# A change to a kernel

A Trainium2 kernel in Tile. Each change is traced through the code before it is run; then its result is given, and at the end why.

## The inputs

The reference program's inputs, by name, type and shape:

~~~text
x: float32 [16, 1024, 64]
adj: int32 [1024, 1024]
L0_gnn_W: float32 [64, 64]
L0_gnn_a: float32 [128, 1]
L1_gnn_w0: float32 [1, 1]
L1_gnn_b0: float32 [1]
L1_gnn_wa: float32 [64]
L1_gnn_ba: float32 [64]
L2_gnn_W: float32 [64, 64]
L2_gnn_a: float32 [128, 1]
L3_gnn_Wh: float32 [4, 64, 64]
L3_gnn_bh: float32 [4, 64]
L3_gnn_Wo: float32 [64, 256]
L3_gnn_bo: float32 [64]
L3_gnn_gamma: float32 [64]
L3_gnn_beta: float32 [64]
~~~

## The kernel

This version passes the check below.

~~~python
from contextlib import ExitStack
import concourse.bass as bass
import concourse.tile as tile
from concourse import bass_isa, mybir
from concourse.masks import make_identity
from concourse._compat import with_exitstack
F32 = mybir.dt.float32
BF16 = mybir.dt.bfloat16
F32R = mybir.dt.float32r
I32 = mybir.dt.int32
AF = mybir.ActivationFunctionType
ALU = mybir.AluOpType
AX = mybir.AxisListType
P = 128
FLT_MAX = 3.4028234e38
LN_EPS = 1e-5
ALPHA = 0.2
INV_SQRT2 = 0.7071067811865476
HEADROOM = 60.0
BIG = 2.0**53
PLAG = 3
@with_exitstack
def kernel_body(
    ctx: ExitStack,
    tc: tile.TileContext,
    x: bass.AP,
    adj: bass.AP,
    L0_W: bass.AP,
    L0_a: bass.AP,
    L1_w0: bass.AP,
    L1_b0: bass.AP,
    L1_wa: bass.AP,
    L1_ba: bass.AP,
    L2_W: bass.AP,
    L2_a: bass.AP,
    L3_Wh: bass.AP,
    L3_bh: bass.AP,
    L3_Wo: bass.AP,
    L3_bo: bass.AP,
    L3_gamma: bass.AP,
    L3_beta: bass.AP,
    out: bass.AP,
):
    nc = tc.nc
    B, N, D = x.shape
    C = N // P
    H = L3_Wh.shape[0]
    HD = H * D
    NP = HD // P
    GB = 4
    NG = B // GB
    HALF = N // 2
    CH = C // 2
    const = ctx.enter_context(tc.tile_pool(name="const", bufs=1))
    small = ctx.enter_context(tc.tile_pool(name="small", bufs=4))
    dram = ctx.enter_context(tc.tile_pool(name="rows", bufs=4, space=bass.MemoryType.DRAM))
    PSUM = bass.MemoryType.PSUM
    early = ExitStack()
    xpool = early.enter_context(tc.tile_pool(name="x", bufs=1))
    xg = []
    for g in range(NG):
        t = xpool.tile([P, C, GB, D], F32, tag=f"x{g}", name=f"x{g}")
        xg.append(t)
    def xb(b):
        return xg[b // GB][:, :, b % GB, :]
    def load_x(b):
        nc.scalar.dma_start(xb(b), x[b].rearrange("(p c) d -> p c d", c=C))
    ident = const.tile([P, P], F32, tag="ident", name="ident")
    make_identity(nc, ident)
    identb = const.tile([P, P], BF16, tag="identb", name="identb")
    nc.vector.tensor_copy(identb, ident)
    identr = const.tile([P, P], F32R, tag="identr", name="identr")
    nc.vector.tensor_copy(identr, ident)
    ones = const.tile([P, P], F32, tag="ones", name="ones")
    nc.vector.memset(ones, 1.0)
    ones2 = const.tile([2, P], F32R, tag="ones2", name="ones2")
    nc.vector.tensor_copy(ones2, ones[:2])
    neg_half = {}
    for n in ((C,), (C, 2)):
        t = const.tile([P, *n], F32, tag=f"neg_half{len(n)}", name=f"neg_half{len(n)}")
        nc.vector.memset(t, -0.5)
        neg_half[n] = t
    headroom = const.tile([P, 1], F32, tag="headroom", name="headroom")
    nc.vector.memset(headroom, HEADROOM)
    def row_bc(ap, n, name):
        t = const.tile([P, n], F32, tag=name, name=name)
        nc.scalar.dma_start(t, ap.partition_broadcast(P))
        return t
    def bc_last(ap, n):
        return ap.unsqueeze(2).to_broadcast([P, ap.shape[1], n])
    def bc_mid(ap, n):
        return ap.unsqueeze(1).to_broadcast([P, n, ap.shape[1]])
    def normalized(y, dst, n, sq):
        def bc(t):
            return t.unsqueeze(len(n) + 1).to_broadcast([P, *n, D])
        st = small.tile([P, *n], F32, tag="ln_sum", name="ln_sum")
        nc.vector.tensor_reduce(st, y, AX.X, ALU.add)
        mean = small.tile([P, *n], F32, tag="ln_mean", name="ln_mean")
        nc.vector.tensor_scalar(mean, st, 1.0 / D, None, ALU.mult)
        nc.gpsimd.tensor_tensor(y, y, bc(mean), ALU.subtract)
        nc.scalar.activation(sq, y, AF.Square)
        vs = small.tile([P, *n], F32, tag="ln_vs", name="ln_vs")
        nc.vector.tensor_reduce(vs, sq, AX.X, ALU.add)
        ve = small.tile([P, *n], F32, tag="ln_ve", name="ln_ve")
        nc.vector.tensor_scalar(ve, vs, 1.0 / D, LN_EPS, ALU.mult, ALU.add)
        rstd = small.tile([P, *n], F32, tag="ln_rstd", name="ln_rstd")
        nc.gpsimd.tensor_tensor(rstd, ve, neg_half[n], ALU.pow)
        nc.gpsimd.tensor_tensor(dst, y, bc(rstd), ALU.mult)
    def leaky(dst, v):
        nc.vector.scalar_tensor_tensor(dst, v, ALPHA, v, ALU.mult, ALU.max)
    masks = [const.tile([P, N], BF16, tag=f"mask{c}", name=f"mask{c}") for c in range(C)]
    empty = const.tile([P, C], F32, tag="empty", name="empty")
    cap = const.tile([P, C], F32, tag="cap", name="cap")
    def pair_features(pool, ps, p):
        pt = ps.tile([P, N], F32, tag="o", name=f"pxT_{p}")
        for c in range(C):
            xs = xg[2 * p // GB][:, c, 2 * p % GB : 2 * p % GB + 2, :].rearrange("p b d -> p (b d)")
            nc.tensor.transpose(pt[:, c * P : (c + 1) * P], xs, ident)
        xT = pool.tile([P, N], F32, tag="xT", name=f"xT_{p}")
        nc.scalar.copy(xT, pt)
        return xT
    E = D + 3
    def gat_weights(pool, ps, W, a, name):
        w = pool.tile([P, 2, E], F32, tag="w", name=f"{name}_w", bufs=1)
        nc.vector.memset(w, 0.0)
        w2 = pool.tile([P, 2, P], F32, tag="w2", name=f"{name}_w2", bufs=1)
        nc.vector.memset(w2, 0.0)
        a_sb = pool.tile([D, 2], F32, tag="a", name=f"{name}_a", bufs=1)
        nc.scalar.dma_start(a_sb, a.rearrange("(t o) u -> o (t u)", o=D))
        wT = pool.tile([D, 2, D], F32, tag="wT", name=f"{name}_wT", bufs=1)
        for i in range(2):
            nc.scalar.dma_start(w[i * D : (i + 1) * D, i, :D], W)
        pt = ps.tile([P, HALF], F32, tag="m", name=f"{name}_pt")
        nc.tensor.transpose(pt[:D, :D], w[:D, 0, :D], ident[:D, :D])
        for i in range(2):
            nc.vector.tensor_copy(wT[:, i, :], pt[:D, :D])
        pa = ps.tile([P, HALF], F32, tag="m", name=f"{name}_pa")
        nc.tensor.matmul(pa[:, :2], wT.rearrange("p i d -> p (i d)"), a_sb, start=True, stop=True)
        wa = pool.tile([P, 2], F32, tag="wa", name=f"{name}_wa", bufs=1)
        nc.vector.tensor_copy(wa, pa[:, :2])
        for i in range(2):
            rows = slice(i * D, (i + 1) * D)
            nc.vector.tensor_copy(w[rows, i, D + 1 :], wa[rows])
            nc.vector.tensor_scalar(w2[rows, i, :], ones[rows, :], wa[rows, 1:2], None, ALU.mult)
        return w, w2
    def gat_layer(pool, ps, W, a, MT, name, to=None):
        w, w2 = gat_weights(pool, ps, W, a, name)
        junk = pool.tile([P, N], BF16, tag="junk", name=f"{name}_junk", bufs=1)
        pairs, st = {}, {}
        def prepare(p):
            xT = pair_features(pool, ps, p)
            hw = pool.tile([P, C, 2, E], F32, tag="hw", name=f"hw_{name}_{p}", bufs=3)
            for c0 in range(0, C, 3):
                n = min(3, C - c0)
                ph = ps.tile([P, HALF], F32, tag="m", name="ph")
                for j in range(n):
                    nc.tensor.matmul(
                        ph[:, j * 2 * E : (j + 1) * 2 * E], xT[:, (c0 + j) * P : (c0 + j + 1) * P],
                        w.rearrange("p i e -> p (i e)"), start=True, stop=True,
                    )
                nc.scalar.copy(
                    hw[:, c0 : c0 + n].rearrange("p c i e -> p (c i e)"), ph[:, : n * 2 * E]
                )
            nc.gpsimd.memset(hw[:, :, :, D : D + 1], 1.0)
            s2s = small.tile([P, C, 2], F32, tag="s2s", name=f"s2s_{name}_{p}")
            nc.vector.tensor_scalar(s2s, hw[:, :, :, D + 2], ALPHA, None, ALU.mult)
            pairs[p] = (xT, hw, s2s)
        def s2_rows(b):
            xT = pairs[b // 2][0]
            pk = ps.tile([P, N], F32, tag="s2", name=f"s2_{name}_{b}")
            for h in range(2):
                cols = slice(h * HALF, (h + 1) * HALF)
                nc.tensor.matmul(pk[:, cols], w2[:, b % 2, :], xT[:, cols], start=True, stop=True)
            mx = small.tile([P, C], F32, tag="mx", name=f"mx_{name}_{b}")
            st[b] = dict(s2=pk, mx=mx)
        def top(b, ic):
            nc.vector.tensor_tensor_reduce(
                out=junk, in0=st[b]["s2"], in1=masks[ic], scale=1.0, scalar=-FLT_MAX,
                op0=ALU.add, op1=ALU.max, accum_out=st[b]["mx"][:, ic : ic + 1],
            )
        def shifts(b):
            s1 = pairs[b // 2][1][:, :, b % 2, D + 1]
            m = small.tile([P, C], F32, tag="m", name="m")
            nc.vector.tensor_tensor(m, s1, st[b]["mx"], ALU.add)
            leaky(m, m)
            nc.vector.tensor_tensor(m, m, cap, ALU.min)
            u = small.tile([P, C], F32, tag="u", name="u")
            nc.vector.tensor_tensor(u, s1, m, ALU.subtract)
            cat = small.tile([P, 3, C], F32, tag="cat", name="cat")
            nc.vector.tensor_copy(cat[:, 0, :].bitcast(F32R), u)
            nc.vector.tensor_tensor(cat[:, 1, :], u, cat[:, 0, :], ALU.subtract)
            nc.vector.scalar_tensor_tensor(cat[:, 2, :], s1, ALPHA, m, ALU.mult, ALU.subtract)
            pt = ps.tile([P, HALF], F32, tag="m", name="pcat")
            nc.tensor.transpose(pt[: 3 * C, :P], cat.rearrange("p t c -> p (t c)"), ident)
            ct = pool.tile([3 * C, P], F32, tag="ct", name="ct")
            nc.vector.tensor_copy(ct, pt[: 3 * C, :P])
            rows = dram.tile([3, N], F32, tag="rows", name=f"rows_{name}_{b}")
            nc.sync.dma_start(rows.rearrange("t (c q) -> (t c) q", q=P), ct)
            u2 = pool.tile([2, N], F32R, tag="u2", name="u2")
            nc.sync.dma_start(u2.bitcast(F32), rows[:2])
            v = pool.tile([P, N], F32, tag="v", name="v")
            nc.sync.dma_start(v, rows[2].partition_broadcast(P))
            st[b].update(u2=u2, v=v)
        def u_rows(b):
            pu = ps.tile([P, N], F32, tag="u", name=f"u_{name}_{b}")
            for h in range(2):
                cols = slice(h * HALF, (h + 1) * HALF)
                nc.tensor.matmul(pu[:, cols], ones2, st[b]["u2"][:, cols], start=True, stop=True)
            st[b]["u"] = pu
        def tile_exp(b, k):
            _, hw, s2s = pairs[b // 2]
            i = b % 2
            q = pool.tile([P, N], F32, tag="q", name="q", bufs=3)
            nc.scalar.activation(q, st[b]["v"], AF.Identity, bias=s2s[:, k, i : i + 1])
            e = pool.tile([P, N], F32, tag="e", name="e", bufs=5)
            nc.vector.scalar_tensor_tensor(
                e, st[b]["u"], hw[:, k, i, D + 2 : D + 3], q, ALU.add, ALU.max
            )
            nc.gpsimd.tensor_tensor(e, e, MT[:, k, :], ALU.add)
            nc.scalar.activation(e, e, AF.Exp)
            return e
        def product(b, k, e):
            hw = pairs[b // 2][1]
            if k == 0:
                st[b]["o"] = ps.tile([P, N], F32, tag="o", name=f"o_{name}_{b}")
            for h in range(2):
                cols = slice(h * HALF, (h + 1) * HALF)
                nc.tensor.matmul(
                    st[b]["o"][: D + 1, cols], hw[:, k, b % 2, : D + 1], e[:, cols],
                    start=(k == 0), stop=(k == C - 1),
                )
        def finish(b):
            o = st.pop(b)["o"]
            oT = pool.tile([D + 1, N], F32, tag="oT", name="oT")
            nc.scalar.copy(oT, o[: D + 1, :])
            v = pool.tile([P, C, D], F32, tag="y", name="y")
            for h in range(2):
                pb_ = ps.tile([P, HALF], F32, tag="m", name="pb")
                pb = pb_[:, : CH * (D + 1)].rearrange("p (c d) -> p c d", d=D + 1)
                for j in range(CH):
                    c = h * CH + j
                    nc.tensor.transpose(pb[:, j, :], oT[:, c * P : (c + 1) * P], ident[: D + 1, : D + 1])
                rt = small.tile([P, CH], F32, tag="rt", name="rt")
                nc.vector.reciprocal(rt, pb[:, :, D])
                nc.vector.tensor_tensor(v[:, h * CH : (h + 1) * CH], pb[:, :, :D], bc_last(rt, D), ALU.mult)
            m = pool.tile([P, C, D], F32, tag="z", name="z")
            nc.scalar.activation(m, v, AF.Exp)
            nc.vector.tensor_scalar(m, m, 1.0, -1.0, ALU.min, ALU.add)
            vf, mf = (t.rearrange("p c d -> p (c d)") for t in (v, m))
            nc.vector.scalar_tensor_tensor(vf, vf, 0.0, mf, ALU.max, ALU.add)
            nc.gpsimd.tensor_tensor(v, v, xb(b), ALU.add)
            normalized(v, xb(b), (C,), m)
            if to is not None:
                nc.sync.dma_start(to[b].rearrange("(p c) d -> p c d", c=C), xb(b))
        prepare(0)
        s2_rows(0)
        for ic in range(C):
            top(0, ic)
        shifts(0)
        s2_rows(1)
        for ic in range(C):
            top(1, ic)
        u_rows(0)
        prepare(1)
        for b in range(B):
            if b + 2 < B:
                s2_rows(b + 2)
            if b + 1 < B:
                shifts(b + 1)
            for k in range(C):
                e = tile_exp(b, k)
                if b + 2 < B:
                    top(b + 2, k)
                product(b, k, e)
                if k == 0 and b > 0:
                    finish(b - 1)
                if k == 3 and b % 2 == 1 and b + 3 < B:
                    prepare((b + 3) // 2)
            if b + 1 < B:
                u_rows(b + 1)
        finish(B - 1)
    class PsGat:
        def __init__(self, stack):
            self.pool = stack.enter_context(tc.tile_pool(name="psg", bufs=1, space=PSUM))
        def tile(self, shape, dtype, tag, name):
            return self.pool.tile(shape, dtype, tag=tag, name=name, bufs=2 if tag == "m" else 1)
    mt_pool = early.enter_context(tc.tile_pool(name="mt", bufs=1))
    MT = mt_pool.tile([P, C, N], BF16, tag="mt", name="mt")
    with ExitStack() as st0:
        psg = PsGat(st0)
        with tc.tile_pool(name="stage", bufs=3) as stage:
            adj_v = adj.rearrange("(p c) n -> c p n", c=C)
            for c in range(C):
                a_sb = stage.tile([P, N], I32, tag="adj", name=f"adj{c}")
                nc.sync.dma_start(a_sb, adj_v[c])
                if c < 2:
                    load_x(c)
                nc.vector.tensor_scalar(
                    masks[c].rearrange("p (k q) -> p k q", k=C),
                    a_sb.rearrange("p (q k) -> p k q", k=C), 0.0, -BIG, ALU.is_le, ALU.mult,
                )
                pt = psg.tile([P, C, P], BF16, tag="m", name="pmT")
                for k in range(C):
                    nc.tensor.transpose(pt[:, k, :], masks[c][:, k * P : (k + 1) * P], identb)
                nc.scalar.copy(MT[:, :, c * P : (c + 1) * P], pt)
                nc.vector.tensor_reduce(empty[:, c : c + 1], masks[c], AX.X, ALU.max)
            for b in range(2, B):
                load_x(b)
            nc.vector.tensor_scalar(cap, empty, 2.0, BIG, ALU.mult, ALU.add)
            nc.vector.tensor_scalar(empty, empty, -1.0 / BIG, None, ALU.mult)
        with tc.tile_pool(name="l0", bufs=2) as l0:
            gat_layer(l0, psg, L0_W, L0_a, MT, "l0")
    w0 = row_bc(L1_w0.rearrange("a b -> (a b)"), 1, "w0")
    b0 = row_bc(L1_b0, 1, "b0")
    wa = row_bc(L1_wa, D, "wa")
    ba = row_bc(L1_ba, D, "ba")
    c0 = const.tile([P, 1], F32, tag="c0", name="c0")
    nc.vector.tensor_scalar(c0, w0, INV_SQRT2, None, ALU.mult)
    LB = 2
    LD = LB * D
    with tc.tile_pool(name="l1", bufs=1) as l1, tc.tile_pool(name="ps1", bufs=4, space=PSUM) as ps1:
        gT = l1.tile([P, C, N], F32R, tag="gT", name="gT")
        for k in range(C):
            nc.vector.tensor_scalar(gT[:, k, :], MT[:, k, :], 0.0, None, ALU.is_equal)
        def channels(g):
            xs = xg[g * LB // GB][:, :, g * LB % GB : g * LB % GB + LB, :]
            z = l1.tile([P, C, LB, D], F32, tag="z", name=f"z{g}")
            nc.scalar.activation(z, xs, AF.Identity, scale=c0, bias=b0)
            zf = z.rearrange("p c b d -> p (c b d)")
            t = l1.tile([P, C * LD], F32, tag="t", name=f"t{g}")
            nc.scalar.activation(t, zf, AF.Abs)
            nc.scalar.activation(t, t, AF.Exp, scale=-1.0)
            u = l1.tile([P, C * LD], F32, tag="u", name=f"u{g}")
            nc.vector.tensor_scalar(u, t, 1.0, None, ALU.add)
            lu = l1.tile([P, C * LD], F32, tag="lu", name=f"lu{g}")
            nc.scalar.activation(lu, u, AF.Ln)
            nc.vector.scalar_tensor_tensor(t, u, -1.0, t, ALU.add, ALU.subtract)
            nc.gpsimd.tensor_tensor(lu, lu, t, ALU.subtract)
            feat = l1.tile([P, C, LB, D], F32, tag="feat", name=f"feat{g}")
            nc.vector.scalar_tensor_tensor(
                feat.rearrange("p c b d -> p (c b d)"), zf, 0.0, lu, ALU.max, ALU.add
            )
            s = u.rearrange("p (n d) -> p n d", d=D)
            nc.gpsimd.tensor_tensor(
                s, feat.rearrange("p c b d -> p (c b) d"), bc_mid(wa, C * LB), ALU.mult
            )
            nc.gpsimd.tensor_tensor(s, s, bc_mid(ba, C * LB), ALU.add)
            s = u.rearrange("p (c f) -> p c f", c=C)
            top = l1.tile([P, LD], F32, tag="top", name=f"top{g}", bufs=2)
            nc.vector.tensor_reduce(top, s.rearrange("p c f -> p f c"), AX.X, ALU.max)
            gtop = l1.tile([P, LD], F32, tag="gtop", name=f"gtop{g}", bufs=2)
            nc.gpsimd.partition_all_reduce(gtop, top, P, bass_isa.ReduceOp.max)
            nc.vector.tensor_tensor(s, s, bc_mid(gtop, C), ALU.subtract)
            ef = l1.tile([P, C, LB, 2, D], F32, tag="ef", name=f"ef{g}")
            nc.scalar.activation(
                ef[:, :, :, 1, :], u.rearrange("p (c b d) -> p c b d", c=C, b=LB), AF.Exp, bias=headroom
            )
            nc.gpsimd.tensor_tensor(ef[:, :, :, 0, :], ef[:, :, :, 1, :], feat, ALU.mult)
            hi = l1.tile([P, C, LB * 2 * D], F32R, tag="efh", name=f"efh{g}", bufs=2)
            lo = l1.tile([P, C, LB * 2 * D], F32R, tag="efl", name=f"efl{g}", bufs=2)
            eff = ef.rearrange("p c b t d -> p c (b t d)")
            nc.scalar.copy(hi, eff)
            nc.vector.tensor_tensor(lo, eff, hi, ALU.subtract)
            fl = l1.tile([P, LD], F32, tag="fl", name=f"fl{g}", bufs=2)
            nc.vector.tensor_reduce(fl, feat.rearrange("p c b d -> p (b d) c"), AX.X, ALU.add)
            pf = ps1.tile([P, HALF], F32, tag="acc", name=f"pf{g}")
            nc.tensor.matmul(pf[:, :LD], ones, fl, start=True, stop=True)
            fs = l1.tile([P, LB, 2, D], F32, tag="fs", name=f"fs{g}", bufs=2)
            nc.vector.memset(fs[:, :, 1, :], float(N))
            nc.vector.tensor_copy(fs[:, :, 0, :], pf[:, :LD].rearrange("p (b d) -> p b d", b=LB))
            return xs, hi, lo, fs
        def weighted(g, xs, hi, lo, fs):
            y = l1.tile([P, C, LB, D], F32, tag="y", name=f"y{g}", bufs=2)
            for ic in range(C):
                po = ps1.tile([P, HALF], F32, tag="acc", name=f"po{g}_{ic}")[:, : LB * 2 * D]
                for k in range(C):
                    for part in (hi, lo):
                        nc.tensor.matmul(
                            po, gT[:, k, ic * P : (ic + 1) * P], part[:, k, :],
                            start=(k == 0 and part is hi), stop=(k == C - 1 and part is lo),
                        )
                nd = l1.tile([P, LB, 2, D], F32, tag="nd", name="nd", bufs=2)
                nc.vector.scalar_tensor_tensor(
                    nd.rearrange("p b t d -> p (b t d)"), fs.rearrange("p b t d -> p (b t d)"),
                    empty[:, ic : ic + 1], po, ALU.mult, ALU.add,
                )
                r = l1.tile([P, LB, D], F32, tag="r", name="r", bufs=2)
                nc.vector.reciprocal(r, nd[:, :, 1, :])
                nc.gpsimd.tensor_tensor(r, nd[:, :, 0, :], r, ALU.mult)
                nc.gpsimd.tensor_tensor(y[:, ic], r, xs[:, ic], ALU.add)
            sq = l1.tile([P, C, LB, D], F32, tag="sq", name=f"sq{g}")
            normalized(y, xs, (C, LB), sq)
        ahead = channels(0)
        for g in range(B // LB):
            now, ahead = ahead, channels(g + 1) if g + 1 < B // LB else None
            weighted(g, *now)
    x3 = dram.tile([B, N, D], F32, tag="x3", name="x3", bufs=1)
    with ExitStack() as st2:
        psg = PsGat(st2)
        with tc.tile_pool(name="l2", bufs=2) as l2:
            gat_layer(l2, psg, L2_W, L2_a, MT, "l2", x3)
    early.close()
    ps_s = ctx.enter_context(tc.tile_pool(name="ps_s", bufs=2, space=PSUM))
    ps_t = ctx.enter_context(tc.tile_pool(name="ps_t", bufs=3, space=PSUM))
    ps_a = ctx.enter_context(tc.tile_pool(name="ps_a", bufs=1, space=PSUM))
    l3 = ctx.enter_context(tc.tile_pool(name="l3", bufs=2))
    ep = ctx.enter_context(tc.tile_pool(name="ep", bufs=2))
    wl = l3.tile([P, NP, 2, D], F32, tag="wl", name="wl", bufs=1)
    for t in range(2):
        nc.scalar.dma_start(
            wl[:, :, t, :], L3_Wh.rearrange("h d c -> (h d) c").rearrange("(n p) c -> p n c", p=P)
        )
    whs = const.tile([P, 2, HD], F32R, tag="whs", name="whs")
    for n in range(NP):
        pt = ps_t.tile([P, HALF], F32, tag="t", name="pwh")
        nc.tensor.transpose(pt[:, :P], wl[:, n].rearrange("p t d -> p (t d)"), ident)
        cols = slice(n * P, (n + 1) * P)
        nc.vector.tensor_copy(whs[:, 0, cols], pt[:, :P])
        nc.vector.tensor_tensor(whs[:, 1, cols], pt[:, :P], whs[:, 0, cols], ALU.subtract)
    wo = l3.tile([D, HD], F32, tag="wo", name="wo", bufs=1)
    nc.scalar.dma_start(wo, L3_Wo)
    woT = const.tile([P, NP, 2, D], F32, tag="woT", name="woT")
    for n in range(NP):
        pt = ps_t.tile([P, HALF], F32, tag="t", name="pwo")
        nc.tensor.transpose(pt[:, :D], wo[:, n * P : (n + 1) * P], ident[:D, :D])
        for t in range(2):
            nc.vector.tensor_copy(woT[:, n, t, :], pt[:, :D])
    bh = const.tile([P, NP], F32, tag="bh", name="bh")
    nc.scalar.dma_start(bh, L3_bh.rearrange("h d -> (h d)").rearrange("(n p) -> p n", p=P))
    bo = row_bc(L3_bo, D, "bo")
    gamma = row_bc(L3_gamma, D, "gamma")
    beta = row_bc(L3_beta, D, "beta")
    other = const.tile([P, P], BF16, tag="other", name="other")
    nc.vector.tensor_scalar(other, ident, -1.0, 1.0, ALU.mult, ALU.add)
    for c in range(C):
        block = masks[c][:, c * P : (c + 1) * P]
        nc.vector.tensor_tensor(block, block, other, ALU.mult)
    lower = const.tile([P, 1], F32, tag="lower", name="lower")
    nc.vector.memset(lower[:D], 0.0)
    nc.vector.memset(lower[D:], 1.0)
    class Group:
        def __init__(self, hls, lhs, vs, qs, done):
            self.total = small.tile([P, 2, CH], F32, tag="total", name="total")
            self.done = done
            self.left = 2
            self.oT = [None, None]
            self.jobs = [
                dict(hl=hls[i], lh=lhs[i], v=vs[i], q=qs[i], group=self, at=i) for i in range(2)
            ]
    def stacks(name):
        hl = l3.tile([P, N], F32R, tag="hl", name=f"hl_{name}", bufs=4)
        lh = l3.tile([P, N], F32R, tag="lh", name=f"lh_{name}", bufs=4)
        return hl, lh
    def move(dst, src):
        nc.sync.dma_start(dst.bitcast(F32), src.bitcast(F32))
    xTs, zTs = {}, {}
    def features(b):
        xr = l3.tile([P, C, D], F32, tag="xr", name=f"xr_{b}", bufs=1)
        xhl = l3.tile([P, C, 2, D], F32R, tag="xhl", name=f"xhl_{b}", bufs=1)
        xT = l3.tile([P, N], F32R, tag="xT", name=f"xT_{b}", bufs=1)
        v = l3.tile([P, C, H, 2, D], F32R, tag="hv", name=f"hv_{b}")
        zTs[b] = l3.tile([P, NP, N], F32, tag="zT", name=f"zT_{b}", bufs=1)
        xTs[b] = (xT, v)
        def load():
            nc.sync.dma_start(xr, x3[b].rearrange("(p c) d -> p c d", c=C))
            nc.scalar.copy(xhl[:, :, 0, :], xr)
            nc.gpsimd.tensor_tensor(xhl[:, :, 1, :], xr, xhl[:, :, 0, :], ALU.subtract)
        def turn(q):
            pt = ps_t.tile([P, CH, P], F32R, tag="t", name="pxT")
            for j in range(CH):
                nc.tensor.transpose(
                    pt[:, j, :], xhl[:, q * CH + j].rearrange("p t d -> p (t d)"), identr
                )
            nc.scalar.copy(xT[:, q * HALF : (q + 1) * HALF], pt.rearrange("p c q -> p (c q)"))
        def values(c):
            ph = ps_t.tile([P, 2, H, D], F32, tag="t", name="phv")
            for j in range(2):
                for t in range(2):
                    nc.tensor.matmul(
                        ph[:, j].rearrange("p h d -> p (h d)"), xT[:, (c + j) * P : (c + j + 1) * P],
                        whs[:, t, :], start=(t == 0), stop=(t == 1),
                    )
            hf = l3.tile([P, 2, H, D], F32, tag="hf", name="hf", bufs=1)
            nc.scalar.copy(v[:, c : c + 2, :, 0, :], ph)
            nc.scalar.copy(hf, ph)
            nc.gpsimd.tensor_tensor(
                v[:, c : c + 2, :, 1, :], hf, v[:, c : c + 2, :, 0, :], ALU.subtract
            )
        return [load] + [lambda q=q: turn(q) for q in range(2)] + [
            lambda c=c: values(c) for c in range(0, C, 2)
        ]
    def pair(unit, b, n):
        def project():
            xT, v = xTs[b]
            ph = ps_s.tile([P, N], F32, tag="s", name=f"phT_{b}_{n}")
            for t in range(2):
                for h in range(2):
                    cols = slice(h * HALF, (h + 1) * HALF)
                    nc.tensor.matmul(
                        ph[:, cols], whs[:, t, n * P : (n + 1) * P], xT[:, cols],
                        start=(t == 0), stop=(t == 1),
                    )
            hi = l3.tile([P, N], F32R, tag="hi", name=f"hi_{b}_{n}", bufs=1)
            lo = l3.tile([P, N], F32R, tag="lo", name=f"lo_{b}_{n}", bufs=1)
            nc.scalar.copy(hi, ph)
            nc.vector.tensor_tensor(lo, ph, hi, ALU.subtract)
            hls, lhs = [], []
            for i in range(2):
                rows = slice(i * D, (i + 1) * D)
                hl, lh = stacks(f"{b}_{n}_{i}")
                move(hl[:D], hi[rows])
                move(hl[D:], lo[rows])
                move(lh[:D], lo[rows])
                move(lh[D:], hi[rows])
                hls.append(hl)
                lhs.append(lh)
            vs = [lambda k, i=i: v[:, k, 2 * n + i].rearrange("p t d -> p (t d)") for i in range(2)]
            for q in range(2):
                unit.append(Group(hls, lhs, vs, (q, q), lambda g, q=q: heads_out(b, n, q, g)))
        return ([] if n else features(b)) + [project]
    def outer(unit, b):
        hold = {}
        def project():
            zT = zTs.pop(b)
            ph = ps_s.tile([P, N], F32, tag="s", name=f"ph2T_{b}")
            for h in range(2):
                cols = slice(h * HALF, (h + 1) * HALF)
                for n in range(NP):
                    nc.tensor.matmul(
                        ph[:, cols], woT[:, n].rearrange("p t d -> p (t d)"), zT[:, n, cols],
                        start=(n == 0), stop=(n == NP - 1),
                    )
            half = l3.tile([P, N], F32R, tag="hi", name=f"half_{b}", bufs=1)
            nc.scalar.activation(half, ph, AF.Identity, scale=lower)
            hl, lh = stacks(f"{b}_o")
            nc.vector.tensor_tensor(hl, ph, half, ALU.subtract)
            move(lh[:D], hl[D:])
            move(lh[D:], hl[:D])
            v = l3.tile([P, C, P], F32R, tag="ov", name=f"ov_{b}")
            hold["hl"], hold["v"] = hl, v
            unit.append(
                Group((hl, hl), (lh, lh), [lambda k: v[:, k, :]] * 2, (0, 1), lambda g: outer_out(b, g))
            )
        def values(q):
            pt = ps_t.tile([P, CH, P], F32R, tag="t", name="pv")
            for j in range(CH):
                k = q * CH + j
                nc.tensor.transpose(pt[:, j, :], hold["hl"][:, k * P : (k + 1) * P], identr)
            nc.scalar.copy(hold["v"][:, q * CH : (q + 1) * CH, :], pt)
        return [project] + [lambda q=q: values(q) for q in range(2)]
    def folded(g):
        a, b = g.oT
        other = ep.tile([P, HALF], F32, tag="swap", name="swap")
        nc.sync.dma_start(other[:D], a[D:])
        nc.sync.dma_start(other[D:], b[:D])
        o = ep.tile([P, HALF], F32, tag="fold", name="fold")
        nc.gpsimd.tensor_tensor(o[:D], a[:D], other[:D], ALU.add)
        nc.gpsimd.tensor_tensor(o[D:], b[D:], other[D:], ALU.add)
        rt = small.tile([P, 2, CH], F32, tag="rt", name="rt")
        nc.vector.reciprocal(rt, g.total)
        return o, rt
    def heads_out(b, n, q, g):
        o, rt = folded(g)
        pt = ps_t.tile([P, HALF], F32, tag="t", name="prt")
        nc.tensor.transpose(pt[: 2 * CH, :P], rt.rearrange("p i r -> p (i r)"), ident)
        rT = small.tile([2 * CH, P], F32, tag="rT", name="rT", bufs=2)
        nc.scalar.copy(rT, pt[: 2 * CH, :P])
        rows = dram.tile([2, HALF], F32, tag="rt", name=f"rt_{b}_{n}_{q}")
        nc.sync.dma_start(rows.rearrange("i (r q) -> (i r) q", q=P), rT)
        r = ep.tile([P, HALF], F32, tag="r", name="r")
        for i in range(2):
            nc.sync.dma_start(r[i * D : (i + 1) * D], rows[i].partition_broadcast(D))
        nc.gpsimd.tensor_tensor(o, o, r, ALU.mult)
        nc.scalar.activation(o, o, AF.Identity, bias=bh[:, n : n + 1])
        leaky(zTs[b][:, n, q * HALF : (q + 1) * HALF], o)
    def outer_out(b, g):
        o, rt = folded(g)
        pt = ps_t.tile([P, CH, 2, D], F32, tag="t", name="po")
        for r in range(CH):
            nc.tensor.transpose(
                pt[:, r].rearrange("p i d -> p (i d)"), o[:, r * P : (r + 1) * P], ident
            )
        xr = ep.tile([P, C, D], F32, tag="xl", name=f"xl_{b}", bufs=1)
        nc.sync.dma_start(xr, x3[b].rearrange("(p c) d -> p c d", c=C))
        v = ep.tile([P, C, D], F32, tag="v", name="v", bufs=1)
        for i in range(2):
            nc.vector.tensor_tensor(
                v[:, i * CH : (i + 1) * CH], pt[:, :, i, :], bc_last(rt[:, i, :], D), ALU.mult
            )
        nc.gpsimd.tensor_tensor(v, v, bc_mid(bo, C), ALU.add)
        leaky(v, v)
        m = ep.tile([P, C, D], F32, tag="m", name="m", bufs=1)
        res = ep.tile([P, C, D], F32, tag="res", name="res", bufs=1)
        normalized(v, m, (C,), res)
        nc.gpsimd.tensor_tensor(m, m, bc_mid(gamma, C), ALU.mult)
        nc.gpsimd.tensor_tensor(m, m, bc_mid(beta, C), ALU.add)
        nc.gpsimd.tensor_tensor(m, m, xr, ALU.add)
        normalized(m, res, (C,), v)
        nc.sync.dma_start(out[b].rearrange("(p c) d -> p c d", c=C), res)
    def scores(job, r):
        ic = job["q"] * CH + r
        hl, lh = job["hl"], job["lh"]
        s = ps_s.tile([P, N], F32, tag="s", name="s")
        for k, rhs in enumerate((hl, lh)):
            for h in range(2):
                cols = slice(h * HALF, (h + 1) * HALF)
                nc.tensor.matmul(
                    s[:, cols], hl[:, ic * P : (ic + 1) * P], rhs[:, cols],
                    start=(k == 0), stop=(k == 1),
                )
        e = l3.tile([P, N], F32, tag="e", name="e", bufs=2 * CH)
        low = small.tile([P, 1], F32, tag="low", name="low")
        nc.vector.tensor_tensor_reduce(
            out=e, in0=s, in1=masks[ic], scale=-1.0, scalar=FLT_MAX,
            op0=ALU.add, op1=ALU.min, accum_out=low,
        )
        nc.scalar.activation(
            e, e, AF.Exp, bias=low, scale=-1.0,
            accum_out=job["group"].total[:, job["at"], r : r + 1],
        )
        job.setdefault("e", []).append(e)
    def turned(job, k):
        pt = ps_t.tile([P, CH, P], F32, tag="t", name="pt")
        for r in range(CH):
            nc.tensor.transpose(pt[:, r, :], job["e"][r][:, k * P : (k + 1) * P], ident)
        pf = pt.rearrange("p r q -> p (r q)")
        hi = l3.tile([P, HALF], F32R, tag="ehi", name="ehi", bufs=PLAG + 2)
        lo = l3.tile([P, HALF], F32R, tag="elo", name="elo", bufs=PLAG + 2)
        nc.scalar.copy(hi, pf)
        nc.vector.tensor_tensor(lo, pf, hi, ALU.subtract)
        job["parts", k] = (hi, lo)
    def product(job, k):
        if k == 0:
            job["o"] = ps_a.tile([P, HALF], F32, tag="acc", name="o")
        hi, lo = job.pop(("parts", k))
        v = job["v"](k)
        nc.tensor.matmul(job["o"], v, hi, start=(k == 0), stop=False)
        nc.tensor.matmul(job["o"], v, lo, start=False, stop=(k == C - 1))
    def finish(job):
        g = job["group"]
        oT = ep.tile([P, HALF], F32, tag="oT", name="oT", bufs=3)
        nc.scalar.copy(oT, job["o"])
        g.oT[job["at"]] = oT
        g.left -= 1
        if not g.left:
            g.done(g)
    lag = []
    def late(step):
        lag.append(step)
        while len(lag) > PLAG:
            lag.pop(0)()
    def consume(job, r):
        for k in (2 * r, 2 * r + 1):
            turned(job, k)
            late(lambda k=k: product(job, k))
            if k == C - 1:
                late(lambda: finish(job))
    order = []
    for b in range(B):
        order.append(("pair", b, 0))
        if 0 < b < B - 1:
            order.append(("outer", b - 1))
        order.append(("pair", b, 1))
    order += [("outer", B - 2), ("outer", B - 1)]
    def preparation(what):
        unit = []
        steps = pair(unit, *what[1:]) if what[0] == "pair" else outer(unit, *what[1:])
        return unit, steps
    unit, steps = preparation(order[0])
    for step in steps:
        step()
    prev = None
    for at, what in enumerate(order):
        last = at + 1 == len(order)
        nxt, steps = ([], []) if last else preparation(order[at + 1])
        jobs = [job for g in unit for job in g.jobs]
        count = CH * len(jobs)
        first = max(count // 2, 6) if not last and order[at + 1][0] == "outer" else 0
        i, total = 0, len(steps)
        for job in jobs:
            for r in range(CH):
                scores(job, r)
                if prev is not None:
                    consume(prev, r)
                i += 1
                while steps and (total - len(steps)) * max(count - 2 - first, 1) < (i - first) * total:
                    steps.pop(0)()
            prev = job
        while steps:
            steps.pop(0)()
        unit = nxt
    for r in range(CH):
        consume(prev, r)
    while lag:
        lag.pop(0)()
_INS = [
    "x", "adj", "L0_gnn_W", "L0_gnn_a", "L1_gnn_w0", "L1_gnn_b0", "L1_gnn_wa", "L1_gnn_ba",
    "L2_gnn_W", "L2_gnn_a", "L3_gnn_Wh", "L3_gnn_bh", "L3_gnn_Wo", "L3_gnn_bo",
    "L3_gnn_gamma", "L3_gnn_beta",
]
_OUTS = [((16, 1024, 64), "float32")]
def kernel(**inputs):
    import numpy as _np
    import concourse.bacc as _bacc
    import concourse.tile as _tile
    from concourse import mybir as _mybir
    from concourse.bass_utils import run_bass_kernel_spmd as _run
    nc = _bacc.Bacc("TRN2", target_bir_lowering=False, num_devices=1)
    arrays, args = {}, []
    for name in _INS:
        a = _np.ascontiguousarray(inputs[name])
        arrays[f"in_{name}_dram"] = a
        args.append(nc.dram_tensor(f"in_{name}_dram", a.shape, _mybir.dt.from_np(a.dtype), kind="ExternalInput").ap())
    for i, (shape, dtype) in enumerate(_OUTS):
        dt = _mybir.dt.from_np(_np.dtype(dtype))
        args.append(nc.dram_tensor(f"out_{i}_dram", shape, dt, kind="ExternalOutput").ap())
    with _tile.TileContext(nc) as tc:
        kernel_body(tc, *args)
    r = _run(nc, [arrays], core_ids=[0])
    got = tuple(r.results[0][f"out_{i}_dram"] for i in range(len(_OUTS)))
    return got[0]
~~~

## The check

Each version is built for the chip and then run in the instruction-level simulator with its race detector on. The run must end, and the outputs must be finite and agree with the reference within bounds. A version can fail by a data race, a semaphore race, a deadlock, NaN or inf, wrong values, a read of memory that it has not written, or a refusal by the build. The simulator fills memory that was never written with NaN and refuses most reads of bytes that still belong to an earlier tile. Tile gives a tile its slot at its first write; tiles of one tag take their slots in the order in which the code first writes them, while other ready work may be reordered; a deadlock over slots is found when the kernel is built.

## Change 1, to the kernel above

~~~diff
--- before.py
+++ after.py
@@ -548,55 +548,103 @@
                 nc.tensor.transpose(pt[:, j, :], hold["hl"][:, k * P : (k + 1) * P], identr)
             nc.scalar.copy(hold["v"][:, q * CH : (q + 1) * CH, :], pt)
         return [project] + [lambda q=q: values(q) for q in range(2)]
-    def folded(g):
+    clock = [0]
+    chains = []
+    def tick():
+        clock[0] += 1
+        due = [c for c in chains if c[0] <= clock[0]]
+        chains[:] = [c for c in chains if c[0] > clock[0]]
+        for _, links in due:
+            links.pop(0)()
+            if links:
+                chains.append((clock[0] + 1, links))
+    def chain(links):
+        links.pop(0)()
+        chains.append((clock[0] + 1, links))
+    def folded(g, name):
         a, b = g.oT
         other = ep.tile([P, HALF], F32, tag="swap", name="swap")
-        nc.sync.dma_start(other[:D], a[D:])
-        nc.sync.dma_start(other[D:], b[:D])
         o = ep.tile([P, HALF], F32, tag="fold", name="fold")
-        nc.gpsimd.tensor_tensor(o[:D], a[:D], other[:D], ALU.add)
-        nc.gpsimd.tensor_tensor(o[D:], b[D:], other[D:], ALU.add)
         rt = small.tile([P, 2, CH], F32, tag="rt", name="rt")
-        nc.vector.reciprocal(rt, g.total)
-        return o, rt
+        def swap():
+            nc.sync.dma_start(other[:D], a[D:])
+            nc.sync.dma_start(other[D:], b[:D])
+            nc.vector.reciprocal(rt, g.total)
+        def add():
+            nc.gpsimd.tensor_tensor(o[:D], a[:D], other[:D], ALU.add)
+            nc.gpsimd.tensor_tensor(o[D:], b[D:], other[D:], ALU.add)
+        return o, rt, swap, add
     def heads_out(b, n, q, g):
-        o, rt = folded(g)
-        pt = ps_t.tile([P, HALF], F32, tag="t", name="prt")
-        nc.tensor.transpose(pt[: 2 * CH, :P], rt.rearrange("p i r -> p (i r)"), ident)
-        rT = small.tile([2 * CH, P], F32, tag="rT", name="rT", bufs=2)
-        nc.scalar.copy(rT, pt[: 2 * CH, :P])
-        rows = dram.tile([2, HALF], F32, tag="rt", name=f"rt_{b}_{n}_{q}")
-        nc.sync.dma_start(rows.rearrange("i (r q) -> (i r) q", q=P), rT)
+        o, rt, swap, add = folded(g, f"{b}_{n}_{q}")
         r = ep.tile([P, HALF], F32, tag="r", name="r")
-        for i in range(2):
-            nc.sync.dma_start(r[i * D : (i + 1) * D], rows[i].partition_broadcast(D))
-        nc.gpsimd.tensor_tensor(o, o, r, ALU.mult)
-        nc.scalar.activation(o, o, AF.Identity, bias=bh[:, n : n + 1])
-        leaky(zTs[b][:, n, q * HALF : (q + 1) * HALF], o)
+        def shares():
+            pt = ps_t.tile([P, HALF], F32, tag="t", name="prt")
+            nc.tensor.transpose(pt[: 2 * CH, :P], rt.rearrange("p i r -> p (i r)"), ident)
+            rT = small.tile([2 * CH, P], F32, tag="rT", name="rT", bufs=2)
+            nc.scalar.copy(rT, pt[: 2 * CH, :P])
+            rows = dram.tile([2, HALF], F32, tag="rt", name=f"rt_{b}_{n}_{q}")
+            nc.sync.dma_start(rows.rearrange("i (r q) -> (i r) q", q=P), rT)
+            for i in range(2):
+                nc.sync.dma_start(r[i * D : (i + 1) * D], rows[i].partition_broadcast(D))
+        def scale():
+            nc.gpsimd.tensor_tensor(o, o, r, ALU.mult)
+        def bias():
+            nc.scalar.activation(o, o, AF.Identity, bias=bh[:, n : n + 1])
+        def act():
+            leaky(zTs[b][:, n, q * HALF : (q + 1) * HALF], o)
+        def both():
+            add()
+            shares()
+        chain([swap, both, scale, bias, act])
+    def normalizing(y, dst, sq):
+        st = small.tile([P, C], F32, tag="ln_sum", name="ln_sum")
+        mean = small.tile([P, C], F32, tag="ln_mean", name="ln_mean")
+        vs = small.tile([P, C], F32, tag="ln_vs", name="ln_vs")
+        ve = small.tile([P, C], F32, tag="ln_ve", name="ln_ve")
+        rstd = small.tile([P, C], F32, tag="ln_rstd", name="ln_rstd")
+        def sums():
+            nc.vector.tensor_reduce(st, y, AX.X, ALU.add)
+            nc.vector.tensor_scalar(mean, st, 1.0 / D, None, ALU.mult)
+            nc.gpsimd.tensor_tensor(y, y, bc_last(mean, D), ALU.subtract)
+        def squares():
+            nc.scalar.activation(sq, y, AF.Square)
+        def variances():
+            nc.vector.tensor_reduce(vs, sq, AX.X, ALU.add)
+            nc.vector.tensor_scalar(ve, vs, 1.0 / D, LN_EPS, ALU.mult, ALU.add)
+            nc.gpsimd.tensor_tensor(rstd, ve, neg_half[(C,)], ALU.pow)
+            nc.gpsimd.tensor_tensor(dst, y, bc_last(rstd, D), ALU.mult)
+        return [sums, squares, variances]
     def outer_out(b, g):
-        o, rt = folded(g)
-        pt = ps_t.tile([P, CH, 2, D], F32, tag="t", name="po")
-        for r in range(CH):
-            nc.tensor.transpose(
-                pt[:, r].rearrange("p i d -> p (i d)"), o[:, r * P : (r + 1) * P], ident
-            )
+        o, rt, swap, add = folded(g, f"{b}_o")
         xr = ep.tile([P, C, D], F32, tag="xl", name=f"xl_{b}", bufs=1)
-        nc.sync.dma_start(xr, x3[b].rearrange("(p c) d -> p c d", c=C))
         v = ep.tile([P, C, D], F32, tag="v", name="v", bufs=1)
-        for i in range(2):
-            nc.vector.tensor_tensor(
-                v[:, i * CH : (i + 1) * CH], pt[:, :, i, :], bc_last(rt[:, i, :], D), ALU.mult
-            )
-        nc.gpsimd.tensor_tensor(v, v, bc_mid(bo, C), ALU.add)
-        leaky(v, v)
         m = ep.tile([P, C, D], F32, tag="m", name="m", bufs=1)
         res = ep.tile([P, C, D], F32, tag="res", name="res", bufs=1)
-        normalized(v, m, (C,), res)
-        nc.gpsimd.tensor_tensor(m, m, bc_mid(gamma, C), ALU.mult)
-        nc.gpsimd.tensor_tensor(m, m, bc_mid(beta, C), ALU.add)
-        nc.gpsimd.tensor_tensor(m, m, xr, ALU.add)
-        normalized(m, res, (C,), v)
-        nc.sync.dma_start(out[b].rearrange("(p c) d -> p c d", c=C), res)
+        def turn():
+            pt = ps_t.tile([P, CH, 2, D], F32, tag="t", name="po")
+            for r in range(CH):
+                nc.tensor.transpose(
+                    pt[:, r].rearrange("p i d -> p (i d)"), o[:, r * P : (r + 1) * P], ident
+                )
+            nc.sync.dma_start(xr, x3[b].rearrange("(p c) d -> p c d", c=C))
+            for i in range(2):
+                nc.vector.tensor_tensor(
+                    v[:, i * CH : (i + 1) * CH], pt[:, :, i, :], bc_last(rt[:, i, :], D), ALU.mult
+                )
+            nc.gpsimd.tensor_tensor(v, v, bc_mid(bo, C), ALU.add)
+        def act():
+            leaky(v, v)
+        def affine():
+            nc.gpsimd.tensor_tensor(m, m, bc_mid(gamma, C), ALU.mult)
+            nc.gpsimd.tensor_tensor(m, m, bc_mid(beta, C), ALU.add)
+            nc.gpsimd.tensor_tensor(m, m, xr, ALU.add)
+        def store():
+            nc.sync.dma_start(out[b].rearrange("(p c) d -> p c d", c=C), res)
+        def wait():
+            pass
+        chain(
+            [swap, add, turn, act, *normalizing(v, m, res), affine, wait, *normalizing(m, res, v), store]
+        )
     def scores(job, r):
         ic = job["q"] * CH + r
         hl, lh = job["hl"], job["lh"]
@@ -675,17 +723,20 @@
         nxt, steps = ([], []) if last else preparation(order[at + 1])
         jobs = [job for g in unit for job in g.jobs]
         count = CH * len(jobs)
-        first = max(count // 2, 6) if not last and order[at + 1][0] == "outer" else 0
+        first = (count if what[0] == "outer" else count - 4) if not last and order[at + 1][0] == "outer" else 0
         i, total = 0, len(steps)
         for job in jobs:
             for r in range(CH):
                 scores(job, r)
                 if prev is not None:
                     consume(prev, r)
+                tick()
                 i += 1
                 while steps and (total - len(steps)) * max(count - 2 - first, 1) < (i - first) * total:
                     steps.pop(0)()
             prev = job
+        while chains and first == count:
+            tick()
         while steps:
             steps.pop(0)()
         unit = nxt
@@ -693,6 +744,8 @@
         consume(prev, r)
     while lag:
         lag.pop(0)()
+    while chains:
+        tick()
 _INS = [
     "x", "adj", "L0_gnn_W", "L0_gnn_a", "L1_gnn_w0", "L1_gnn_b0", "L1_gnn_wa", "L1_gnn_ba",
     "L2_gnn_W", "L2_gnn_a", "L3_gnn_Wh", "L3_gnn_bh", "L3_gnn_Wo", "L3_gnn_bo",
~~~

### Trace

1. Hunks in diff order.
 - `clock`, `chains`, `tick`, `chain`: Python-time deferral. A chain runs its first link at once and one more per tick.
 - `folded`: split into `swap` (ep tag `swap`, small tag `rt`) and `add` (ep tag `fold`).
 - `heads_out`: chain `[swap, both, scale, bias, act]`; touches PSUM tag `t`, `rT`, DRAM `rt`, ep `r`, and `zTs[b]` (tag `zT`, bufs=1).
 - `normalizing`: three links over small tags `ln_sum`, `ln_mean`, `ln_vs`, `ln_ve`, `ln_rstd` (bufs=4).
 - `outer_out`: thirteen links over ep tags `xl`, `v`, `m`, `res`, each bufs=1.
 - Main loop: new `first`, a `tick()` per iteration, a flush when `first == count`, and a final `while chains: tick()`.

2. Timing of a finish. C=8, CH=4, PLAG=3. A job scored in slot j is consumed in slot j+1. After its r=3, `lag` holds [p6, p7, finish]. The next consume pops p6 and p7 at r=0 and finish at r=1, k=2. So finish comes in slot j+2, r=1, before that iteration's `tick()`. A heads chain then emits swap and both at r=1, scale at r=2, bias at r=3, act at r=0 of slot j+3.

3. Could `zTs.pop(b)` in `outer` come before the last `act` of batch b? The last job of pair (b,1) is slot 3, so its finish is iteration 5 (from 0) of pair (b+1,0) and its act is iteration 8. There count=16 and first=12, and the loop pops when `(total - len(steps)) * 2 < (i - 12) * 3`, first true at i=13, the end of iteration 12. Act precedes the pop by four iterations. The key is present and all four quarters of zT are emitted first.

4. The same for outer 15, prepared during outer 14. There count=8 and `first = count` gives 8, so no step runs inside the loop. The finish of pair (15,1) comes at iteration 5; iteration 7 emits bias; act is left over. `while chains and first == count: tick()` emits it before `steps.pop(0)()` reaches project. Closed by that flush.

5. zT has one slot. In the ordinary flow, the first group of pair (b+1,0) has its finish at iteration 13 and its act in the following unit, after project at iteration 12. At the end, the first act of zT_15 is iteration 0 of pair (15,1), while outer 14's project is emitted at iteration 12 there. Does this inversion block? zT_15's write must await project's reads of zT_14, but project needs nothing made from zT_15. Held meanwhile are two `fold` and two `r` tiles, those of pair (15,0); the third group finishes at iteration 13, after project. There is no cycle: the write simply sits until the matmuls end.

6. Operands of the moved lines. GpSimd works on `o`, `other`, `v`, `m`, `y`, all SBUF; PSUM `pt` is read only by ScalarE and VectorE. `reciprocal(rt, g.total)` moved up, yet both `scores` accumulations of each share were emitted before finish. `bc_last(mean, D)` gives [P, C, D], the shape the old `bc` gave. The `name` argument of `folded` is unused. Legal.

7. Outer chain in a middle batch. Finish is iteration 5 of pair (b+1,1). Swap and add fall at iteration 5, turn at 6, act 7, sums 8, squares 9, variances 10, affine 11, wait 12, sums 13, squares 14, variances 15, store at iteration 0 of the next unit. The next outer chain begins more than a whole unit later, so the single slots of `v`, `m`, `res`, `xl` never meet a second chain. Heads chains alongside use none of the `ln_*` tags.

8. The last two batches: can chains 14 and 15 overlap? The order ends `("outer", B - 2), ("outer", B - 1)`. Chain 14 starts in outer 15, slot 1, r=1: swap and add at r=1, turn at r=2, act at r=3. The unit is then over; `first` is 0 because `last` holds, so there is no flush. The tail `consume(prev, r)` has no tick. `while lag` then runs the finish of outer 15's last job, which emits chain 15's swap. Only afterwards does `while chains: tick()` advance both together:
 - T1: 14 sums, 15 add
 - T2: 14 squares, 15 turn
 - T3: 14 variances, 15 act
 - T4: 14 affine, 15 sums
 - T5: 14 wait, 15 squares
 - T6: 14 second sums, 15 variances
 - T7: 14 second squares, 15 affine
 - T8: 14 second variances, 15 wait
 - T9: 14 store.

9. Slots in that overlap. At T2 v_15 is first written, but v_14 is still in use: T3 reads it as `y`, and `*normalizing(m, res, v)` writes it as `sq` at T7 and reads it at T8. With bufs=1, v_15's first write waits until T8's reduce of chain 14 is done. By itself this is like step 5: chain 14 could run ahead, provided nothing in it needs chain 15.

10. Does chain 14 need chain 15? The tag `ln_sum` is first written in this code order: 14 first (T1), 15 first (T4), 14 second (T6), 15 second. Tiles of one tag are first written in that order, so 14's second `tensor_reduce(st, y, ...)` must follow 15's first. The four slots do not alter the order. Following the needs:
 - 15's first `ln_sum` reduces v_15, so it needs `turn` and `act` of chain 15;
 - v_15 needs v_14's slot;
 - v_14 is released after chain 14's second squares and variances;
 - those need `y` less `mean`, hence chain 14's second `ln_sum`;
 - which comes after 15's first `ln_sum`.

 The circle is closed. `ln_mean` closes it in the same way.

11. Does the `wait` link break it? It moves 14's second sums from T5 to T6; 15's first sums is at T4 either way. It does not. The order of the `tile()` calls (both of 14's before both of 15's) would have avoided the circle, but a slot goes by first write. In the old code `outer_out` ran whole, so 14's second `ln_sum` came ahead of anything of 15.

12. Other possibilities. A race on `v` is excluded, as Tile holds the slot until release. Python itself ends: each tick pops a link. SBUF use does not grow, as tags and bufs are the same.

13. Weighing. Ordering of zT and the heads chains holds. A fault is the slot circle between outer 14 and outer 15 over `v` (bufs=1) and `ln_sum`; it follows from emission order alone, so it does not vary with timing. The forecast is a deadlock found while the kernel is built; the residual doubt is how strictly the order within a tag binds while slots are free.

Verdict before the run: it deadlocks (chance of passing: 22 in 100).

### Result

The version deadlocked.

~~~text
DeadlockException: Deadlock detected!
Tile v_31526 (needed by I-31554, InstTensorTensor from kernel.py::631) is waiting for a slot of tag 'v' (without tag= or offset=, a tile's tag is its name) of pool 'ep' (bufs=1); all of that tag's slots are held by v_31321.
If the tiles on a line above must be live at the same time, raise bufs= for their tag or give some of them another tag.
  line 770, in kernel: with _tile.TileContext(nc) as tc:
~~~

## Trying a fix

Steps 8 to 10 found it: v_31526, wanted at line 631, is batch 15's `v`, and v_31321 is batch 14's, held in the one slot (bufs=1) of pool 'ep'. Batch 14's chain must be fully emitted before batch 15's starts, which also covers `m` and `res`.

~~~diff
--- before.py
+++ after.py
@@ -736,5 +736,5 @@
                     steps.pop(0)()
             prev = job
-        while chains and first == count:
+        while chains and (last or first == count):
             tick()
         while steps:
~~~

At the end of the last unit only outer 14's chain is open, stopped after act. Draining it there emits both its `ln_sum` writes and its store before the tail's finish starts chain 15, so the circle cannot form. No tile or byte is added, and other units are unchanged. The remaining doubt is a second fault behind the deadlock, such as the late zT_15 write of step 5; its order looks sound. Chance of passing: 90 in 100.

The patched version passed the check.

The run confirms that ending chain 14 before chain 15 starts removes the deadlock and that no second fault shows; the patched version was not run on a chip. The patch cures the fault for the check. It gives up spreading the rest of chain 14 over the final drain beside chain 15. "must be fully emitted" is too strong: emission through chain 14's second variances would open the circle.

## Why change 1 failed

The deciding rule, given with the check, is that a slot goes by first write, in code order within a tag. The `v` half of the circle is what the message shows; the `ln_sum` half is inferred from the code.

On a chip. The build stops while the instructions are being ordered, so no program exists and nothing reaches a chip.

The trace in hindsight. The verdict before the run was right. Steps 8 to 10 decided it: both chains alive in the final drain, `v` with one slot, and the interleaved `ln_sum` order. The tick table recounts correctly.

Two details are false. Step 6: "both `scores` accumulations of each share"; `total` is [P, 2, CH] with CH=4, so each job makes four accumulations, eight per group, one for each share and all emitted before the finish. Its conclusion stands. Step 5 counts two `r` tiles as held while the zT_15 write waits. The waiting `leaky` reads only `o`, and `scale`, the last reader of `r`, needs nothing of zT, so only the `fold` tiles are held by that wait. That there is no cycle still holds.

Step 13's doubt, how strictly the order within a tag binds while slots are free, is settled as far as the deadlock can show it. The zT inversion of step 5 blocks nothing: the patched version keeps that emission order and builds.

To carry over. When a routine that ran whole is cut into links emitted over several ticks, list which two instances can be alive together, the final drain included. Then compare the first-write order of every shared tag with the releases in each tag whose slots those instances can fill; here bufs=1 made one tile enough.
